# A change to a kernel

A Trainium2 kernel in raw Bass. Each change is traced through the code before it is run; then its result is given, and at the end why.

## The inputs

From the reference program:

~~~python
kernel_name = 'mk_adj_resnorm_d4_adj_r2_55eff1'
~~~

The reference program's inputs, by name, type and shape:

~~~text
x: float32 [128, 128, 256]
adj: float32 [128, 128, 128]
L0_gnn_W1: float32 [512, 256]
L0_gnn_b1: float32 [512]
L0_gnn_gamma: float32 [512]
L0_gnn_beta: float32 [512]
L0_gnn_W2: float32 [256, 512]
L0_gnn_b2: float32 [256]
L1_gnn_W: float32 [256, 512]
L2_gnn_W1: float32 [256, 256]
L2_gnn_b1: float32 [256]
L2_gnn_W2: float32 [256, 256]
L2_gnn_b2: float32 [256]
L2_gnn_W3: float32 [256, 256]
L2_gnn_b3: float32 [256]
L3_gnn_kernel: float32 [256, 256]
~~~

## The kernel

This version passes the check below. Parts that the changes do not touch are left out, as marked.

~~~python
from contextlib import ExitStack
import concourse.bass as bass
from concourse import mybir
F32 = mybir.dt.float32
F32R = mybir.dt.float32r
ALU = mybir.AluOpType
ACT = mybir.ActivationFunctionType
AX_X = mybir.AxisListType.X
LN_EPS = 1e-5
DEG_EPS = 1e-6
TINY = 1.1754944e-38
BANK = dict(R0=1, R1=0, Ax2=0, Tr=0, GP=4, H1=1, Gx=1, XAB=2, AXB=2, TK=2, H2=0, xT=4, P=4,
            H2W=6, H1W=6, G=(5, 7), AP3=7, Ax3=7, W2=2, BW=3)
BANKS = 8
BANK_OF = {
    ('G', 0): (2, 3), ('W2', 0): 0, ('Tr', 0): 1, ('G', 1): (4, 5), ('Gx', 0): 6, ('BW', 0): 7, ('R0', 0): 2,
    ('G', 2): (0, 1), ('Tr', 1): 3, ('R1', 0): 6, ('Gx', 1): 4, ('P', 0): 5, ('R0', 1): 2, ('Tr', 2): 4,
    ('R1', 1): 7, ('Gx', 2): 0, ('G', 3): (1, 2), ('P', 1): 5, ('GP', 0): 7, ('Tr', 3): 2, ('R1', 2): 3,
    ('xT', 0): 0, ('G', 4): (4, 5), ('XAB', 0): 6, ('GP', 1): 0, ('R0', 3): 3, ('AXB', 0): 4, ('P', 2): 6,
    ('Tr', 4): 1, ('xT', 1): 2, ('R1', 3): 3, ('XAB', 1): 4, ('P', 3): 2, ('H1', 0): 6, ('AXB', 1): 4,
    ('Gx', 4): 7, ('H1W', 0): 0, ('GP', 2): 6, ('H2', 0): 4, ('R0', 4): 5, ('R1', 4): 7, ('xT', 2): 1,
    ('G', 5): (2, 3), ('H2W', 0): 4, ('GP', 3): 6, ('H1', 1): 5, ('XAB', 2): 0, ('H1W', 1): 4, ('Tr', 5): 5,
    ('H2', 1): 7, ('P', 4): 0, ('H2W', 1): 4, ('Gx', 5): 2, ('Ax2', 2): 3, ('xT', 3): 5, ('TK', 0): 6,
    ('H1', 2): 2, ('XAB', 3): 3, ('GP', 4): 6, ('H1W', 2): 5, ('AXB', 3): 0, ('H2', 2): 2, ('TK', 1): 3,
    ('R0', 61): 5, ('G', 62): (6, 7), ('H2W', 58): 3, ('AP3', 58): 1, ('Tr', 62): 2, ('Ax2', 59): 5,
    ('xT', 60): 6, ('Gx', 62): 7, ('H1', 59): 3, ('XAB', 60): 4, ('R0', 62): 0, ('R1', 62): 1,
    ('G', 63): (6, 7), ('P', 61): 2, ('AXB', 60): 4, ('Gx', 63): 7, ('H2', 59): 1, ('P', 62): 2,
    ('GP', 61): 6, ('H2W', 59): 4, ('R0', 63): 5, ('Ax3', 58): 1, ('xT', 61): 7, ('R1', 63): 6,
    ('AP3', 59): 4, ('GP', 62): 5, ('H1', 60): 7, ('AXB', 61): 0, ('TK', 58): 6, ('P', 63): 2,
    ('H1W', 60): 4, ('H2', 60): 7, ('Ax2', 61): 6, ('Ax3', 59): 0, ('xT', 62): 1, ('H2W', 60): 4,
    ('H1', 61): 5, ('XAB', 62): 6, ('GP', 63): 2, ('AP3', 60): 3, ('TK', 59): 1, ('H1W', 61): 5,
    ('AXB', 62): 6, ('H2W', 61): 1, ('AXB', 63): 4, ('Ax3', 60): 0, ('Ax2', 62): 6, ('H1', 62): 2,
    ('TK', 60): 3, ('H1W', 62): 1, ('H2', 62): 4, ('Ax3', 61): 5, ('H1', 63): 6, ('H2W', 62): 2,
    ('TK', 61): 7, ('H1W', 63): 3, ('AP3', 62): 1, ('H2W', 63): 4, ('Ax3', 62): 6, ('AP3', 63): 5,
    ('TK', 63): 3,
}
FIRST, LAST = 7, 62
MASKED = 60
def build(nc, x, adjT, w1T, w2T, wab, v1, v2, v3, wk, columns, rows, eye, out):
    NP, C, GP_, D = x.shape
    DH = w1T.shape[2]
    KD, KH = D // C, DH // C
    assert (C, GP_, D, DH) == (128, 2, 256, 512) and NP % 2 == 0 and NP > 8
    with ExitStack() as ctx:
        def sb(name, shape, dt=F32):
            return ctx.enter_context(nc.sbuf_tensor(name, [C, *shape], dt))
        def hi_lo(name, shape):
            return [sb(f"{name}_hi", shape, F32R), sb(f"{name}_lo", shape, F32R)]
        def sem(name):
            return ctx.enter_context(nc.semaphore(name))
        psum = ctx.enter_context(nc.psum_tensor("psum", [C, BANKS, 512], F32))
        w2g = sb("w2g", [KH, D])
        w1T_s, w2c_s = hi_lo("w1T", [KD, DH]), hi_lo("w2c", [KH, D + 2])
        wab_s, wk_s = hi_lo("wab", [KD, 2 * D]), hi_lo("wk", [KD, D])
        v_s = [hi_lo(f"v{j}", [KD, D]) for j in range(3)]
        columns_s, rows_b = sb("columns", [3 * KH + 2 * KD]), sb("rows", [2, D])
        gamma_c, beta_c, b1_c = (columns_s[:, j * KH:(j + 1) * KH] for j in range(3))
        c1_c, c2_c = (columns_s[:, 3 * KH + j * KD:3 * KH + (j + 1) * KD] for j in range(2))
        b2half, c3_b = sb("b2half", [D]), rows_b[:, 1]
        beta_b, w2mean, betaW = sb("beta_b", [KH, C]), sb("w2mean", [D]), sb("betaW", [D])
        ones, ident = sb("ones", [C]), sb("ident", [C])
        eps_c = sb("eps_c", [1])
        RING = 4
        x_in = sb("x_in", [RING, 2, D])
        at_in = sb("at_in", [RING, 2, C])
        HT = sb("HT", [2, C], F32R)
        ht_count, be = sb("ht_count", [2]), sb("be", [2])
        be_inv, be_r, be_rest = sb("be_inv", [2]), sb("be_r", [2], F32R), sb("be_rest", [2])
        BH = sb("BH", [2, 2 * C + 2], F32R)
        dn_max, dn_inv, dinv = sb("dn_max", [2]), sb("dn_inv", [2]), sb("dinv", [2])
        Gl, Gd = sb("Gl", [2, C]), sb("Gd", [2, C])
        dinv_row = nc.dram_tensor("dinv_row", (C, 2), F32, kind="Internal").ap()
        dinv_b = sb("dinv_b", [C, 2])
        GT = [sb(f"GT{b}", [2, C]) for b in range(2)]
        GT_s = [hi_lo(f"GT{b}", [2, C]) for b in range(2)]
# ... lines 76 to 82 stand in the diff
        A = [hi_lo(f"A{b}", [2, C]) for b in range(RING)]
        A_f = [sb(f"A{b}_f", [2, C]) for b in range(RING)]
        degm, rdeg = sb("degm", [2]), sb("rdeg", [2])
        x1 = [sb(f"x1{b}", [2, D]) for b in range(2)]
        x1T = hi_lo("x1T", [KD, 2, C])
        xa, xbw = sb("xa", [2, D]), hi_lo("xbw", [2, D + 2])
        x2, x2c = sb("x2", [2, D]), [sb(f"x2c{b}", [2, D]) for b in range(2)]
        ax2 = hi_lo("ax2", [KD, 2, C])
        h1_f, h1_s, h1w = sb("h1_f", [KD, 2, C]), hi_lo("h1", [KD, 2, C]), sb("h1w", [2, D])
        h2_f, h2_s, h2w = sb("h2_f", [KD, 2, C]), hi_lo("h2", [KD, 2, C]), hi_lo("h2w", [2, D])
        x3 = sb("x3", [2, D])
        nz, nz_count, mask = sb("nz", [2, D]), sb("nz_count", [2]), sb("mask", [2])
        ax3 = hi_lo("ax3", [KD, 2, C])
        tk = sb("tk", [2, D])
        x4 = [sb(f"x4{b}", [2, D]) for b in range(2)]
        w1T_f = r_f[:].rearrange("p (k a) g c -> p k (a g c)", k=KD)
        wab_f = [h1_f[:].rearrange("p m g c -> p (m g c)"), h2_f[:].rearrange("p m g c -> p (m g c)")]
        v_f, wk_f = [x3[:], x4[0][:], x4[1][:]], tk[:]
        class Norm:
            def __init__(self, name, sums=True, lag=0, moments=None):
                if sums:
                    self.s = sb(f"{name}_s", [2, D])
                self.st, self.pad, self.lag = sb(f"{name}_st", [2, 6]), sb(f"{name}_pad", [1]), lag
                self.moments = sb(f"{name}_mv", [2, 2])
                if moments is not None:
                    self.in_psum = psum[:, moments, 0:4].rearrange("p (g t) -> p g t", g=2)
                self.std, self.rstd = sb(f"{name}_std", [2]), sb(f"{name}_rstd", [2])
                self.shift, self.shifted = sb(f"{name}_shift", [2]), sem(f"{name}_shifted")
                self.summed, self.stats = sem(f"{name}_summed"), sem(f"{name}_stats")
                self.varied, self.rooted = sem(f"{name}_varied"), sem(f"{name}_rooted")
                self.inverted, self.done = sem(f"{name}_inverted"), sem(f"{name}_done")
            def mv(self, p):
                return self.in_psum if self.lag and FIRST <= p + self.lag < LAST else self.moments
        n1, n2 = Norm("n1", sums=False), Norm("n2", lag=2, moments=BANK["H1W"])
        n3, n4 = Norm("n3", lag=4, moments=BANK["AP3"]), Norm("n4", lag=5, moments=BANK["H1"])
        w2T_f = [n3.s[:], n4.s[:]]
        eye_loaded, columns_loaded, rows_loaded, w2_loaded = (
            sem(s) for s in ("eye_loaded", "columns_loaded", "rows_loaded", "w2_loaded"))
        wab_loaded = [sem(f"wab_loaded{j}") for j in range(2)]
        v_loaded = [sem(f"v_loaded{j}") for j in range(4)]
        w1_loaded = [sem(f"w1_loaded{j}") for j in range(2)]
        table_loaded = sem("table_loaded")
        consts_step, beta_made, w1_hi, w1_lo, w2_scaled, w2_step = (
            sem(s) for s in ("consts_step", "beta_made", "w1_hi", "w1_lo", "w2_scaled", "w2_step"))
        betaW_made, wab_hi, wab_lo, v_hi, v_lo, b2_made = (
            sem(s) for s in ("betaW_made", "wab_hi", "wab_lo", "v_hi", "v_lo", "b2_made"))
        x_loaded, at_loaded = ([sem(f"{name}_loaded{j}") for j in range(RING)] for name in ("x", "at"))
        stored = [sem(f"stored{j}") for j in range(2)]
        pe_did = {s: sem(f"pe_{s}") for s in BANK}
        ht_made, ht_counted, be_max, be_made, be_hi, be_lo, bh_high, bh_made = (
            sem(s) for s in ("ht_made", "ht_counted", "be_max", "be_made", "be_hi", "be_lo", "bh_high", "bh_made"))
        dn_step, dinv_made, gl_made, gd_made = (sem(s) for s in ("dn_step", "dinv_made", "gl_made", "gd_made"))
        dinv_stored, dinv_spread = sem("dinv_stored"), sem("dinv_spread")
        w_hi, w_lo, gt_made, gx_hi, gx_lo = (sem(s) for s in ("w_hi", "w_lo", "gt_made", "gx_hi", "gx_lo"))
# ... lines 137 to 142 stand in the diff
        gt_hi, gt_lo = sem("gt_hi"), sem("gt_lo")
        a_hi, a_lo, a_copied = sem("a_hi"), sem("a_lo"), sem("a_copied")
        x1T_hi, x1T_lo = sem("x1T_hi"), sem("x1T_lo")
        xa_out, xbw_hi, xbw_lo = sem("xa_out"), sem("xbw_hi"), sem("xbw_lo")
        agg_made = sem("agg_made")
        x2c_made = sem("x2c_made")
        ax2_hi, ax2_lo = sem("ax2_hi"), sem("ax2_lo")
        h1_relu, h1_hi, h1_lo, h1w_out = (sem(s) for s in ("h1_relu", "h1_hi", "h1_lo", "h1w_out"))
        h2_relu, h2_hi, h2_lo, h2w_hi, h2w_lo = (sem(s) for s in ("h2_relu", "h2_hi", "h2_lo", "h2w_hi", "h2w_lo"))
        x3_nz, mask_made = sem("x3_nz"), sem("mask_made")
        tk_masked = sem("tk_masked")
        ax3_hi, ax3_lo, tk_relu = sem("ax3_hi"), sem("ax3_lo"), sem("tk_relu")
        def begun(pair):
            return pair >= 0
        def upto(pair):
            return min(pair, NP - 1) + 1
        def bank(stage, pair):
            return BANK_OF.get((stage, pair), BANK[stage])
        def in_loop(pair, lag):
            return FIRST <= pair + lag < LAST
        def spread(pair):
            return 16 * (pair - FIRST + 1)
        def turned(pair):
            return pair + 1 if pair < FIRST else FIRST + max(0, pair - LAST + 1)
        def inputs(p):
            return 16 * (p // RING + 1)
        def f(ap):
            return ap.bitcast(F32)
        def bc(ap, shape, axis):
            return ap.unsqueeze(axis).to_broadcast(shape)
        def low(e, dst, src, signal):
            return e.tensor_tensor(dst[1][:], src, f(dst[0][:]), ALU.subtract).then_inc(signal, 1)
        def low_r(e, p, h):
            e.wait_ge(r_hi[h], upto(p))
            if begun(p - 1):
                e.wait_ge(pe_did["P"], upto(p - 1))
            half = slice(2 * h, 2 * h + 2)
            e.tensor_tensor(r_s[1][:, half], r_f[:, half], f(r_s[0][:, half]), ALU.subtract).then_inc(r_lo[h], 1)
        def add_squares(e, p):
            e.wait_ge(sq_made, upto(p))
            if begun(p - 1):
                e.wait_ge(sq_sum, upto(p - 1))
            e.tensor_tensor(sq2[:], sq[:, 0:2], sq[:, 2:4], ALU.add).then_inc(sq_half, 1)
        def sum_squares(e, p):
            e.wait_ge(sq_half, upto(p))
            if begun(p - 1):
                e.wait_ge(pe_did["P"], upto(p - 1))
            e.tensor_tensor(sq1[:], sq2[:, 0], sq2[:, 1], ALU.add).then_inc(sq_sum, 1)
        def low_p(e, p):
            e.wait_ge(p_hi, upto(p))
            if begun(p - 1):
                e.wait_ge(pe_did["GP"], upto(p - 1))
            low(e, p_s, p_f[:], p_lo)
        def make_xb(e, p):
            e.wait_ge(b2_made, 1)
            e.wait_ge(x_loaded[p % RING], inputs(p))
            if begun(p - 1):
                e.wait_ge(n1.summed, upto(p - 1))
            e.tensor_tensor(xb[:], x_in[:, p % RING], bc(b2half[:], [C, 2, D], 1), ALU.add).then_inc(xb_made, 1)
# ... lines 202 to 212 left out
        def sum_n4(e, p):
            if p >= MASKED:
                e.wait_ge(tk_relu, upto(p))
                e.wait_ge(n4.done, upto(p - 1))
                e.tensor_tensor(n4.s[:], tk[:], x3[:], ALU.add).then_inc(n4.summed, 1)
            else:
                e.wait_ge(tk_masked, upto(p))
                e.tensor_tensor(n4.s[:], n4.s[:], x3[:], ALU.add).then_inc(n4.summed, 1)
        def low_w1(e, h):
            half = slice(h * 2 * C, (h + 1) * 2 * C)
# ... lines 223 to 240 left out
        def _(sp):
# ... lines 242 to 245 left out
            def input_free(p):
                sp.wait_ge(pe_did["Gx"], upto(p))
                sp.wait_ge(xb_made, upto(p))
                sp.wait_ge(pe_did["G"], upto(p))
# ... lines 250 to 259 left out
            def spread_dinv(p):
                sp.wait_ge(dinv_made, upto(p))
                if in_loop(p - 1, 0):
# ... lines 263 to 265 left out
                if in_loop(p - 1, 0):
                    sp.wait_ge(gt_made, upto(p - 1))
# ... lines 268 to 270 left out
            def load_w1(h):
                half = slice(h * 2 * C, (h + 1) * 2 * C)
# ... lines 273 to 278 left out
            def fill():
# ... lines 280 to 284 left out
                sp.dma_start(ident[:], eye).then_inc(eye_loaded, 16)
# ... lines 286 to 307 left out
            def body(n):
                if n + 2 < NP:
                    reload(n + 2)
                if n < LAST:
# ... lines 312 to 319 left out
        def _(pe):
            ALL = slice(None)
# ... lines 322 to 329 left out
                for t, ab in enumerate(terms):
                    a, b = ab
                    last = mm(o, a[state], b[1 - state], False, stop and t == len(terms) - 1)
                return last
            def part(s, *idx):
                return [s[0][idx], s[1][idx]]
            def cols(m):
                return slice(m * C, (m + 1) * C)
            def propagate_T(stage, p, state, adj):
                for m in range(KD):
                    for g in range(2):
                        last = mm(psum[:, bank(stage, p), (2 * m + g) * C:(2 * m + g + 1) * C],
                                  state[:, g, cols(m)], adj[:, g, :], True, True)
                last.then_inc(pe_did[stage], 1)
            def by_state(stage, p, stateT, w):
                return [(psum[:, bank(stage, p), g * D:(g + 1) * D],
                         [(part(stateT, ALL, m, g), part(w, ALL, m)) for m in range(KD)]) for g in range(2)]
            def G(p):
                pe.wait_ge(bh_made, upto(p))
                pe.wait_ge(w_lo, upto(p))
                for g in range(2):
                    last = mm(psum[:, bank("G", p)[g], 0:2 * C + 2], HT[:, g, :], BH[:, g, :], True, True)
                last.then_inc(pe_did["G"], 1)
            def Tr(p):
                if p == 0:
                    pe.wait_ge(eye_loaded, 16)
                pe.wait_ge(gd_made, upto(p))
                for g in range(2):
                    last = pe.transpose(psum[:, bank("Tr", p), cols(g)], Gd[:, g, :], ident[:])
                last.then_inc(pe_did["Tr"], 1)
            def Gx(p):
                pe.wait_ge(gt_made, upto(p))
                pe.wait_ge(x_loaded[p % RING], inputs(p))
                propagate_T("Gx", p, x_in[:, p % RING], GT[p % 2])
            def R(p, h):
                if p == 0:
                    pe.wait_ge(w1_lo, h + 1)
                outs = [(psum[:, bank(f"R{h}", p), (m % 2) * 2 * C:(m % 2 + 1) * 2 * C],
                         [(part(w1T_s, ALL, kk, cols(m)), part(gx, ALL, kk)) for kk in range(KD)])
                        for m in (2 * h, 2 * h + 1)]
                pe.wait_ge(gx_hi, upto(p))
                for j, (o, terms) in enumerate(outs):
                    early(o, terms, 0)
                    if j == 0:
                        pe.wait_ge(gx_lo, upto(p))
                    last = late(o, terms, 0)
                last.then_inc(pe_did[f"R{h}"], 1)
            def P(p, h):
                if p == 0 and h == 0:
                    pe.wait_ge(w2_step, 4)
                outs = [(psum[:, bank("P", p) + g, 0:D + 2],
                         [(part(r_s, ALL, m, g), part(w2c_s, ALL, m)) for m in (2 * h, 2 * h + 1)]) for g in range(2)]
                pe.wait_ge(r_hi[h], upto(p))
                for o, terms in outs:
                    early(o, terms, 1, start=h == 0)
                pe.wait_ge(r_lo[h], upto(p))
                for o, terms in outs:
# ... lines 387 to 392 stand in the diff
            def GP(p):
                outs = [(psum[:, bank("GP", p), g * D:(g + 1) * D],
                         [(part(GT_s[p % 2], ALL, g), part(p_s, ALL, g))]) for g in range(2)]
                pe.wait_ge(p_hi, upto(p))
                pe.wait_ge(gt_lo, upto(p))
                for j, (o, terms) in enumerate(outs):
                    early(o, terms, 0)
                    if j == 0:
                        pe.wait_ge(p_lo, upto(p))
                    last = late(o, terms, 0)
                last.then_inc(pe_did["GP"], 1)
            def xT(p):
                pe.wait_ge(n1.done, upto(p))
                for m in range(KD):
                    for g in range(2):
                        last = pe.transpose(psum[:, bank("xT", p), (2 * m + g) * C:(2 * m + g + 1) * C],
                                            x1[p % 2][:, g, cols(m)], ident[:])
                last.then_inc(pe_did["xT"], 1)
            def XAB(p):
                if p == 0:
                    pe.wait_ge(wab_lo, 2)
                outs = [(psum[:, bank("XAB", p) + g, :],
                         [(part(x1T, ALL, m, g), part(wab_s, ALL, m)) for m in range(KD)]) for g in range(2)]
                pe.wait_ge(x1T_hi, upto(p))
                for o, terms in outs:
                    early(o, terms, 1)
                pe.wait_ge(x1T_lo, upto(p))
                for o, terms in outs:
                    last = late(o, terms, 1)
                last.then_inc(pe_did["XAB"], 1)
            def AXB(p):
                outs = [(psum[:, bank("AXB", p) + g, 0:D + 2],
                         [(part(A[p % RING], ALL, g), part(xbw, ALL, g))]) for g in range(2)]
                pe.wait_ge(xbw_hi, upto(p))
                pe.wait_ge(a_hi, upto(p))
                pe.wait_ge(a_lo, upto(p))
                if bank("AXB", p) == bank("XAB", p):
                    pe.wait_ge(xbw_lo, upto(p))
                for o, terms in outs:
                    early(o, terms, 0)
                pe.wait_ge(xbw_lo, upto(p))
                for o, terms in outs:
                    last = late(o, terms, 0)
                last.then_inc(pe_did["AXB"], 1)
            def Ax2(p):
                pe.wait_ge(n2.done, upto(p))
                pe.wait_ge(a_copied, upto(p))
                propagate_T("Ax2", p, x2, A_f[p % RING])
            def H1(p):
                if p == 0:
                    pe.wait_ge(v_lo, 1)
                outs = [(psum[:, bank("H1", p), m * 2 * C:(m + 1) * 2 * C],
                         [(part(v_s[0], ALL, kk, cols(m)), part(ax2, ALL, kk)) for kk in range(KD)])
                        for m in range(KD)]
                pe.wait_ge(ax2_hi, upto(p))
                for j, (o, terms) in enumerate(outs):
                    early(o, terms, 0)
# ... lines 450 to 516 left out
            def fill():
                pe.wait_ge(consts_step, 1)
                keep_busy(BANKS - 1, 10)
                G(0)
                w2_columns()
                Tr(0)
                G(1)
                Gx(0)
                betaW_rows()
                pe.wait_ge(gd_made, 1)
# ... lines 527 to 529 left out
                G(2)
                Tr(1)
                pe.wait_ge(gx_lo, 1)
                R(0, 1)
                pe.wait_ge(gd_made, 2)
                Gx(1)
                pe.wait_ge(r_relu[1], 1)
                P(0, 0)
                pe.wait_ge(r_relu[0], 1)
                R(1, 0)
                P(0, 1)
                squares(0)
                pe.wait_ge(gx_lo, 2)
                Tr(2)
                pe.wait_ge(betaW_made, 1)
                R(1, 1)
                pe.wait_ge(gd_made, 3)
                Gx(2)
                pe.wait_ge(r_relu[0], 2)
                G(3)
                pe.wait_ge(p_made, 1)
                P(1, 0)
                pe.wait_ge(r_relu[1], 2)
                GP(0)
                pe.wait_ge(gd_made, 4)
                R(2, 0)
                P(1, 1)
                Tr(3)
# ... lines 558 to 566 left out
                G(4)
# ... lines 568 to 573 left out
                pe.wait_ge(gd_made, 5)
                AXB(0)
                pe.wait_ge(xbw_lo, 1)
                P(2, 0)
                P(2, 1)
                pe.wait_ge(gx_lo, 4)
                Tr(4)
# ... lines 581 to 591 left out
                P(3, 0)
# ... lines 593 to 596 left out
                P(3, 1)
# ... lines 598 to 612 left out
                G(5)
# ... lines 614 to 626 left out
                pe.wait_ge(gd_made, 6)
                AXB(2)
                pe.wait_ge(h1_relu, 2)
                Tr(5)
# ... lines 631 to 633 left out
                P(4, 0)
                P(4, 1)
# ... lines 636 to 671 left out
                G(6)
# ... lines 673 to 682 left out
                pe.wait_ge(gd_made, 7)
                AP3(2)
                pe.wait_ge(x1T_lo, 5)
                P(5, 0)
                P(5, 1)
                squares(5)
                pe.wait_ge(ax2_lo, 4)
                Tr(6)
# ... lines 691 to 703 left out
            def body(n):
# ... lines 705 to 710 left out
                G(n)
# ... lines 712 to 721 left out
                pe.wait_ge(gd_made, n + 1)
                AP3(n - 4)
                pe.wait_ge(x1T_lo, n - 1)
                pe.wait_ge(gd_made, n + 1)
                P(n - 1, 0)
                P(n - 1, 1)
# ... lines 728 to 741 left out
            def drain():
# ... lines 743 to 747 left out
                G(62)
# ... lines 749 to 755 left out
                Tr(62)
                pe.wait_ge(r_relu[0], 62)
                Ax2(59)
                pe.wait_ge(gd_made, 63)
# ... lines 760 to 772 left out
                G(63)
                pe.wait_ge(gt_hi, 63)
                pe.wait_ge(h1_relu, 60)
                P(61, 0)
                P(61, 1)
                squares(61)
                pe.wait_ge(r_relu[0], 63)
                Tr(63)
                pe.wait_ge(gd_made, 64)
# ... lines 782 to 787 left out
                P(62, 0)
                pe.wait_ge(h1w_out, 60)
                GP(61)
                P(62, 1)
# ... lines 792 to 817 left out
                P(63, 0)
                pe.wait_ge(n3.summed, 60)
                H1W(60)
                P(63, 1)
# ... lines 822 to 898 left out
            for n in range(FIRST, LAST):
# ... lines 900 to 902 left out
        def _(act):
# ... lines 904 to 940 left out
            def round_r(p, h):
                act.wait_ge(r_relu[h], upto(p))
                if begun(p - 1):
                    act.wait_ge(pe_did["P"], upto(p - 1))
# ... lines 945 to 957 left out
            def copy_GT(p):
                act.wait_ge(pe_did["Tr"], turned(p))
                if in_loop(p - 1, 0):
                    act.wait_ge(gt_made, upto(p - 1))
# ... lines 962 to 965 left out
                copy(GT[p % 2][:].rearrange("p a b -> p (a b)"),
                     psum[:, bank("Tr", p), 0:2 * C]).then_inc(gt_made, 1)
            def round_GT(p):
                if begun(p - 2):
                    act.wait_ge(pe_did["GP"], upto(p - 2))
                if in_loop(p, 0):
                    act.wait_ge(gt_made, upto(p))
                    copy(GT_s[p % 2][0][:], GT[p % 2][:]).then_inc(gt_hi, 1)
                    return
                copy(GT_s[p % 2][0][:].rearrange("p a b -> p (a b)"),
                     psum[:, bank("Tr", p), 0:2 * C]).then_inc(gt_hi, 1)
# ... lines 977 to 991 left out
            def square_mean(p):
                b = bank("P", p)
                act.wait_ge(pe_did["P"], upto(p))
                act.activation(h_mean2[:], psum[:, b:b + 2, D], ACT.Square, scale=1.0 / DH).then_inc(hm2, 1)
# ... lines 996 to 1064 left out
            def round_weights(p):
                act.wait_ge(at_loaded[p % RING], inputs(p))
                if begun(p - 1):
                    act.wait_ge(pe_did["G"], upto(p - 1))
# ... lines 1069 to 1074 left out
            def round_w1(h):
                half = slice(h * 2 * C, (h + 1) * 2 * C)
# ... lines 1077 to 1435 left out
            for n in range(FIRST, LAST):
# ... lines 1437 to 1439 left out
        def _(dve):
# ... lines 1441 to 1453 left out
                dve.memset(nm.pad[:], 0.0)
                if begun(p - 1):
                    dve.wait_ge(nm.rooted, upto(p - 1))
                for g in range(2):
                    last = dve.bn_aggr(nm.mv(p)[:, g, :], nm.st[:, g, :])
                last.then_inc(nm.varied, 1)
            def moments(nm, p):
                stats(nm, p)
                mean_var(nm, p)
            def invert(nm, p):
                dve.wait_ge(nm.rooted, upto(p))
                if begun(p - 1):
                    dve.wait_ge(nm.done, upto(p - 1))
                dve.reciprocal(nm.rstd[:], nm.std[:]).then_inc(nm.inverted, 1)
            def shift(nm, p):
                dve.wait_ge(nm.inverted, upto(p))
                dve.scalar_tensor_tensor(out=nm.shift[:], in0=nm.mv(p)[:, :, 0], scalar=-1.0, in1=nm.rstd[:],
                                         op0=ALU.mult, op1=ALU.mult).then_inc(nm.shifted, 1)
            def invert_shift(nm, p):
                invert(nm, p)
                shift(nm, p)
            def make_x1(p):
                invert(n1, p)
                if begun(p - 2):
                    dve.wait_ge(pe_did["xT"], upto(p - 2))
                    dve.wait_ge(n2.summed, upto(p - 2))
                dve.wait_ge(n1.inverted, upto(p))
                for g in range(2):
                    last = dve.tensor_scalar(x1[p % 2][:, g, :], sum_in_psum(p, g), n1.mv(p)[:, g, 0:1],
                                             n1.rstd[:, g:g + 1], ALU.subtract, ALU.mult)
                last.then_inc(n1.done, 1)
            def low_psum(stage, dst, high_made, signal, p):
                dve.wait_ge(high_made, upto(p))
                low(dve, dst, flat(bank(stage, p)), signal)
            def low_x1T(p):
                low_psum("xT", x1T, x1T_hi, x1T_lo, p)
            def low_h2w(p):
                low_psum("H2W", h2w, h2w_hi, h2w_lo, p)
            def low_ax2(p):
                low_psum("Ax2", ax2, ax2_hi, ax2_lo, p)
            def low_ax3(p):
                low_psum("Ax3", ax3, ax3_hi, ax3_lo, p)
            def low_gx(p):
                low_psum("Gx", gx, gx_hi, gx_lo, p)
            def low_xbw(p):
                dve.wait_ge(xbw_hi, upto(p))
                dve.wait_ge(xa_out, upto(p))
                b = bank("XAB", p)
                dve.tensor_tensor(xbw[1][:, :, 0:D], psum[:, b:b + 2, D:2 * D],
                                  f(xbw[0][:, :, 0:D]), ALU.subtract).then_inc(xbw_lo, 1)
            def count_nonzero(p):
                dve.wait_ge(n3.done, upto(p))
                if begun(p - 1):
                    dve.wait_ge(n4.summed, upto(p - 1))
                for g in range(2):
                    last = dve.tensor_scalar(nz[:, g, :], x3[:, g, :], 0.0, 0.0, ALU.not_equal, ALU.add,
                                             accum_out=nz_count[:, g:g + 1])
                last.then_inc(x3_nz, 1)
                dve.wait_ge(x3_nz, upto(p))
                dve.tensor_scalar(mask[:], nz_count[:], 0.0, None, ALU.is_gt).then_inc(mask_made, 1)
            def scale_G(p):
                b = bank("G", p)
                both = slice(b[0], b[1] + 1, b[1] - b[0])
                dn = psum[:, b[1], 2 * C + 2:2 * C + 4]
                dve.wait_ge(pe_did["G"], upto(p))
                dve.tensor_reduce(dn, psum[:, both, 2 * C:2 * C + 2], AX_X, ALU.add).then_inc(dn_step, 1)
                dve.wait_ge(dn_step, 3 * p + 1)
                dve.tensor_scalar(dn_max[:], dn, TINY, None, ALU.max).then_inc(dn_step, 1)
                dve.wait_ge(dn_step, 3 * p + 2)
                dve.reciprocal(dn_inv[:], dn_max[:]).then_inc(dn_step, 1)
                dve.wait_ge(dn_step, 3 * p + 3)
                if p > FIRST and in_loop(p - 1, 0):
                    dve.wait_ge(dinv_stored, spread(p - 1))
                dve.scalar_tensor_tensor(out=dinv[:], in0=dn, scalar=0.0, in1=dn_inv[:],
                                         op0=ALU.is_gt, op1=ALU.mult).then_inc(dinv_made, 1)
                if in_loop(p, 0):
                    if in_loop(p - 1, 0):
                        dve.wait_ge(gt_made, upto(p - 1))
                    else:
                        dve.wait_ge(pe_did["Tr"], turned(p - 1))
                    dve.tensor_reduce(Gd[:], psum[:, both, 0:2 * C].rearrange("p g (h c) -> p g c h", h=2),
                                      AX_X, ALU.add).then_inc(gd_made, 1)
                    return
                dve.wait_ge(dinv_made, upto(p))
                if begun(p - 1):
                    dve.wait_ge(pe_did["Tr"], turned(p - 1))
                if in_loop(p - 1, 0):
                    dve.wait_ge(gt_made, upto(p - 1))
                dve.tensor_tensor(Gl[:], psum[:, both, C:2 * C], bc(dinv[:], [C, 2, C], 2),
                                  ALU.mult).then_inc(gl_made, 1)
                dve.wait_ge(gl_made, turned(p))
                for g in range(2):
                    last = dve.scalar_tensor_tensor(out=Gd[:, g, :], in0=psum[:, b[g], 0:C],
                                                    scalar=dinv[:, g:g + 1], in1=Gl[:, g, :],
                                                    op0=ALU.mult, op1=ALU.add)
                last.then_inc(gd_made, 1)
            def count_edges(p):
                dve.wait_ge(at_loaded[p % RING], inputs(p))
                if begun(p - 1):
                    dve.wait_ge(pe_did["G"], upto(p - 1))
                dve.tensor_scalar(HT[:], at_in[:, p % RING], 0.0, None, ALU.not_equal).then_inc(ht_made, 1)
                dve.wait_ge(ht_made, upto(p))
                dve.tensor_reduce(ht_count[:], f(HT[:]), AX_X, ALU.add).then_inc(ht_counted, 1)
            def invert_edges(p):
                dve.wait_ge(ht_counted, upto(p))
                dve.tensor_scalar(be[:], ht_count[:], 1.0, None, ALU.max).then_inc(be_max, 1)
                dve.wait_ge(be_max, upto(p))
# ... lines 1561 to 1571 stand in the diff
                                         in1=eps_c[:].to_broadcast([C, 2]),
                                         op0=ALU.add, op1=ALU.max).then_inc(hve, 1)
            def make_p(p):
                b = bank("P", p)
                dve.wait_ge(hstd, upto(p))
                dve.reciprocal(h_rstd[:], h_std[:]).then_inc(hrstd, 1)
                if p == 0:
                    dve.wait_ge(betaW_made, 1)
                dve.wait_ge(hrstd, upto(p))
                if begun(p - 1):
                    dve.wait_ge(p_hi, upto(p - 1))
                    dve.wait_ge(p_lo, upto(p - 1))
                for g in range(2):
                    last = dve.scalar_tensor_tensor(out=p_f[:, g, :], in0=psum[:, b + g, 0:D],
                                                    scalar=h_rstd[:, g:g + 1], in1=betaW[:],
                                                    op0=ALU.mult, op1=ALU.add)
                last.then_inc(p_made, 1)
            def node_degree(p):
                b = bank("AXB", p)
                dve.wait_ge(pe_did["AXB"], upto(p))
                dve.tensor_scalar(degm[:], psum[:, b:b + 2, D], DEG_EPS, None, ALU.max).then_inc(deg_step, 1)
                dve.wait_ge(deg_step, 2 * p + 1)
                dve.reciprocal(rdeg[:], degm[:]).then_inc(deg_step, 1)
            def make_agg(p):
                b = bank("AXB", p)
                dve.wait_ge(xa_out, upto(p))
                dve.wait_ge(deg_step, 2 * p + 2)
                for g in range(2):
                    o = psum[:, b + g, 0:D]
                    last = dve.scalar_tensor_tensor(out=o, in0=o, scalar=rdeg[:, g:g + 1], in1=xa[:, g, :],
                                                    op0=ALU.mult, op1=ALU.add)
                last.then_inc(agg_made, 1)
            def sum_n2(p):
                b = bank("AXB", p)
                dve.wait_ge(agg_made, upto(p))
                if begun(p - 1):
                    dve.wait_ge(n2.done, upto(p - 1))
                dve.scalar_tensor_tensor(out=n2.s[:], in0=psum[:, b:b + 2, 0:D], scalar=0.0, in1=x1[p % 2][:],
                                         op0=ALU.max, op1=ALU.add).then_inc(n2.summed, 1)
            def sum_n1(p):
                dve.wait_ge(pe_did["GP"], upto(p))
                dve.wait_ge(xb_made, upto(p))
                dve.scalar_tensor_tensor(out=flat(bank("GP", p)),
                                         in0=xb[:].rearrange("p g d -> p (g d)"), scalar=2.0,
                                         in1=flat(bank("GP", p)), op0=ALU.mult,
                                         op1=ALU.add).then_inc(n1.summed, 1)
            def sum_n3(p):
                dve.wait_ge(pe_did["AP3"], upto(p))
                dve.wait_ge(x2c_made, upto(p))
                if begun(p - 1):
                    dve.wait_ge(n3.done, upto(p - 1))
                dve.tensor_tensor(n3.s[:].rearrange("p g d -> p (g d)"), flat(bank("AP3", p)),
                                  x2c[p % 2][:].rearrange("p g d -> p (g d)"), ALU.add).then_inc(n3.summed, 1)
            def scale_w2():
                dve.wait_ge(columns_loaded, 16)
                dve.wait_ge(w2_loaded, 16 * 2)
                for m in range(KH):
                    dve.tensor_scalar(w2g[:, m, :], w2T_f[m // 2][:, m % 2], gamma_c[:, m:m + 1], None,
                                      ALU.mult).then_inc(w2_scaled, 1)
            def mean_w2():
                dve.wait_ge(pe_did["W2"], 1)
                dve.tensor_scalar(w2mean[:], psum[:, bank("W2", 0), 0:D], 1.0 / DH, None, ALU.mult).then_inc(w2_step, 1)
# ... lines 1634 to 1655 left out
            def fill():
# ... lines 1657 to 1673 left out
                scale_G(0)
# ... lines 1675 to 1680 left out
                scale_G(1)
# ... lines 1682 to 1690 left out
                scale_G(2)
# ... lines 1692 to 1696 left out
                scale_G(3)
# ... lines 1698 to 1707 left out
                scale_G(4)
# ... lines 1709 to 1759 left out
                scale_G(5)
# ... lines 1761 to 1781 left out
                low_ax2(2)
                low_x1T(3)
                make_p(4)
                sum_n3(1)
                stats(n3, 1)
                mean_var(n3, 1)
                low_p(dve, 4)
                stats(n4, 0)
                invert(n3, 1)
                mean_var(n4, 0)
                shift(n3, 1)
                sum_n1(4)
                low_xbw(3)
                invert(n4, 0)
                shift(n4, 0)
                stats(n1, 4)
                node_degree(3)
                mean_var(n1, 4)
                make_agg(3)
                low_ax3(1)
                sum_n2(3)
                stats(n2, 3)
                mean_var(n2, 3)
                invert(n2, 3)
                shift(n2, 3)
                make_x1(4)
                count_nonzero(1)
                low_x1T(4)
                low_h2w(2)
                low_ax2(3)
                scale_G(6)
                count_edges(7)
                invert_edges(7)
                low_xbw(4)
                sum_n3(2)
                stats(n3, 2)
                mean_var(n3, 2)
                stats(n4, 1)
                invert(n3, 2)
                mean_var(n4, 1)
                shift(n3, 2)
                invert(n4, 1)
                shift(n4, 1)
                wide_var(5)
                make_p(5)
                node_degree(4)
                make_agg(4)
                sum_n2(4)
                low_ax3(2)
                stats(n2, 4)
                low_gx(6)
                mean_var(n2, 4)
                sum_n1(5)
                stats(n1, 5)
                mean_var(n1, 5)
                invert(n2, 4)
                shift(n2, 4)
# ... lines 1839 to 1848 stand in the diff
                low_xbw(n - 2)
                sum_n3(n - 4)
                moments(n3, n - 4)
                stats(n4, n - 5)
                invert(n3, n - 4)
                dve.wait_ge(h1_relu, n - 2)
                mean_var(n4, n - 5)
                shift(n3, n - 4)
                invert_shift(n4, n - 5)
                wide_var(n - 1)
                make_p(n - 1)
                node_degree(n - 2)
                make_agg(n - 2)
                sum_n2(n - 2)
                low_ax3(n - 4)
                stats(n2, n - 2)
                low_gx(n)
                dve.wait_ge(h1w_out, n - 2)
                mean_var(n2, n - 2)
                sum_n1(n - 1)
                moments(n1, n - 1)
                invert_shift(n2, n - 2)
            def drain():
                scale_G(62)
                low_h2w(58)
                make_x1(60)
                count_nonzero(57)
                low_ax2(59)
                count_edges(63)
                sum_n3(58)
                invert_edges(63)
                low_x1T(60)
                stats(n3, 58)
                low_gx(62)
                make_xb(dve, 61)
                add_squares(dve, 61)
                mean_var(n3, 58)
                scale_G(63)
                stats(n4, 57)
                low_xbw(60)
                invert(n3, 58)
                wide_var(61)
                make_p(61)
                shift(n3, 58)
                node_degree(60)
                low_p(dve, 61)
                make_agg(60)
                sum_n2(60)
                stats(n2, 60)
                mean_var(n2, 60)
                sum_n1(61)
                low_h2(dve, 59)
                stats(n1, 61)
                mean_var(n4, 57)
                mean_var(n1, 61)
                low_gx(63)
                invert(n2, 60)
# ... lines 1906 to 2034 left out
            for n in range(FIRST, LAST):
# ... lines 2036 to 2038 left out
        def _(pool):
# ... lines 2040 to 2045 left out
            def spread_high(p):
                pool.wait_ge(be_hi, upto(p))
                if begun(p - 1):
                    pool.wait_ge(pe_did["G"], upto(p - 1))
# ... lines 2050 to 2055 left out
            def scale_GT(p):
                pool.wait_ge(gd_made, upto(p))
                pool.wait_ge(dinv_spread, spread(p))
                pool.wait_ge(gt_made, upto(p - 1))
# ... lines 2060 to 2062 left out
                pool.tensor_tensor(GT[p % 2][:], Gd[:], dinv_b[:].rearrange("p c g -> p g c"), ALU.mult).then_inc(gt_made, 1)
            def low_GT(p):
                pool.wait_ge(gt_made, upto(p))
# ... lines 2066 to 2069 left out
            def make_x2c(p):
# ... lines 2071 to 2074 left out
                pool.tensor_tensor(x2c[p % 2][:], x2[:], bc(c3_b, [C, 2, D], 1), ALU.add).then_inc(x2c_made, 1)
# ... lines 2076 to 2214 left out
            for n in range(FIRST, LAST):
# ... lines 2216 to 2223 left out
    N, C, D = x.shape
# ... lines 2225 to 2250 left out
~~~

## The check

Each version is built for the chip and then run in the instruction-level simulator with its race detector on. The run must end, and the outputs must be finite and agree with the reference within bounds. A version can fail by a data race, a semaphore race, a deadlock, NaN or inf, wrong values, a read of memory that it has not written, or a refusal by the build. The simulator fills memory that was never written with NaN and refuses most reads of bytes that still belong to an earlier tile.

## Change 1, to the kernel above

~~~diff
--- before.py
+++ after.py
@@ -76,7 +76,7 @@
         gx = hi_lo("gx", [KD, 2, C])
         r_f, r_s = sb("r_f", [KH, 2, C]), hi_lo("r", [KH, 2, C])
         sq, sq2, sq1 = sb("sq", [KH, 2, C]), sb("sq2", [2, 2, C]), sb("sq1", [2, C])
-        h_mean2 = sb("h_mean2", [2])
+        h_mean2, h_sq = sb("h_mean2", [2]), sb("h_sq", [2])
         h_veps, h_std, h_rstd = sb("h_veps", [2]), sb("h_std", [2]), sb("h_rstd", [2])
         p_f, p_s = sb("p_f", [2, D]), hi_lo("p", [2, D])
         xb = sb("xb", [2, D])
@@ -137,6 +137,7 @@
         r_relu, r_hi = [sem(f"r_relu{j}") for j in range(2)], [sem(f"r_hi{j}") for j in range(2)]
         r_lo = [sem(f"r_lo{j}") for j in range(2)]
         sq_made, sq_half, sq_sum = sem("sq_made"), sem("sq_half"), sem("sq_sum")
+        sq_added = sem("sq_added")
         hm2, hv, hve, hstd, hrstd = (sem(s) for s in ("h_mean2", "h_var", "h_veps", "h_std", "h_rstd"))
         deg_step = sem("deg_step")
         p_made, p_hi, p_lo, xb_made = sem("p_made"), sem("p_hi"), sem("p_lo"), sem("xb_made")
@@ -387,6 +388,13 @@
                     late(o, terms, 1, stop=h == 1)
             def squares(p):
                 pe.wait_ge(sq_sum, upto(p))
+                if p + 1 < LAST:
+                    if p == 0:
+                        pe.wait_ge(eye_loaded, 16)
+                    for g in range(2):
+                        last = pe.transpose(psum[:, bank("P", p) + g, 3 * C:4 * C], sq1[:, g, :], ident[:])
+                    last.then_inc(pe_did["P"], 1)
+                    return
                 for g in range(2):
                     last = mm(psum[:, bank("P", p) + g, D + 2:D + 3], sq1[:, g, :], ones[:, 0:1], True, True)
                 last.then_inc(pe_did["P"], 1)
@@ -1561,11 +1569,21 @@
                 if begun(p - 1):
                     dve.wait_ge(bh_made, upto(p - 1))
                 dve.reciprocal(be_inv[:], be[:]).then_inc(be_made, 1)
+            def add_columns(p):
+                b = bank("P", p)
+                dve.wait_ge(pe_did["P"], upto(p))
+                if begun(p - 1):
+                    dve.wait_ge(hv, upto(p - 1))
+                dve.tensor_reduce(h_sq[:], psum[:, b:b + 2, 3 * C:4 * C], AX_X, ALU.add).then_inc(sq_added, 1)
             def wide_var(p):
                 b = bank("P", p)
+                if p + 1 < LAST:
+                    add_columns(p)
+                    dve.wait_ge(sq_added, upto(p))
                 h_var = psum[:, b:b + 2, D + 4]
                 dve.wait_ge(hm2, upto(p))
-                dve.scalar_tensor_tensor(out=h_var, in0=psum[:, b:b + 2, D + 2], scalar=1.0 / DH,
+                dve.scalar_tensor_tensor(out=h_var, in0=h_sq[:] if p + 1 < LAST else psum[:, b:b + 2, D + 2],
+                                         scalar=1.0 / DH,
                                          in1=h_mean2[:], op0=ALU.mult, op1=ALU.subtract).then_inc(hv, 1)
                 dve.wait_ge(hv, upto(p))
                 dve.scalar_tensor_tensor(out=h_veps[:], in0=h_var, scalar=LN_EPS,
@@ -1839,10 +1857,10 @@
             def body(n):
                 make_x1(n - 2)
                 count_nonzero(n - 5)
+                scale_G(n)
                 low_x1T(n - 2)
                 low_h2w(n - 4)
                 low_ax2(n - 3)
-                scale_G(n)
                 if n + 1 < NP:
                     count_edges(n + 1)
                     invert_edges(n + 1)
~~~

### Trace

1. Hunks in order.
- Hunk 1: new SBUF tensor `h_sq`, [128, 2] fp32.
- Hunk 2: new semaphore `sq_added`.
- Hunk 3: for `p + 1 < LAST` (p = 0..60), `squares(p)` issues two `pe.transpose` of `sq1[:, g, :]` into `psum[:, bank("P", p) + g, 384:512]` in place of the one-column matmuls at `D + 2`; `pe_did["P"]` still rises once.
- Hunk 4: new `add_columns(p)` on DVE reduces those columns into `h_sq` and raises `sq_added`; `wide_var(p)` reads `h_sq` for p ≤ 60.
- Hunk 5: in DVE `body(n)`, `scale_G(n)` moves ahead of `low_x1T(n - 2)`, `low_h2w(n - 4)`, `low_ax2(n - 3)`.

2. Arithmetic. The old `mm(o, sq1[:, g, :], ones[:, 0:1])` contracts over the partitions k of `sq1`: out[c] = Σ_k sq1[k, g, c]. The transpose gives T[c, k] = sq1[k, g, c], and the reduce along X gives Σ_k T[c, k] on partition c. The sum is the same. Input [128, 2, 128] reduces to [128, 2], the shape of `h_sq`.

3. Columns and legality. `P` writes columns 0:258, `h_var` sits at `D + 4` = 260, `square_mean` reads 256. The transposes fill 384:512, all 128 partitions, ending at the bank edge, so the reduce reads only written bytes. fp32 transpose with `ident` into PSUM, and a DVE reduce with one PSUM input, are legal operands. `ident` is covered by `pe.wait_ge(eye_loaded, 16)` at p = 0. The transposes follow `P(p, 1)`, whose `late` carries `stop=h == 1`, so no later matmul accumulates on cleared bits. A `G(n)` into bank 5 uses columns 0:258, and `dn` uses `b[1]`, columns 258:260; neither meets 384:512.

4. Counts. `pe_did["P"]` gets one increment per pair on either branch. `sq_added` rises once per p in 0..60, so `dve.wait_ge(sq_added, upto(p))` asks for p + 1 with p + 1 increments issued: 1 at p = 0, 61 at p = 60. For p = 61..63 both `squares` and `wide_var` take the old path under the same test. Overwrite of `h_sq` is closed by `dve.wait_ge(hv, upto(p - 1))`. Overwrite of `sq1` is closed by `pe_did["P"], upto(p - 1)` in `sum_squares`.

5. Who touches the P banks after `pe_did["P"]`? ScalarE runs `square_mean(p)`: `act.wait_ge(pe_did["P"], upto(p))`, then reads `psum[:, b:b + 2, D]` and raises `hm2`. In the passing code the first DVE access to these banks stood behind `dve.wait_ge(hm2, upto(p))`. Now `add_columns(p)` comes before that wait and holds only `pe_did["P"], upto(p)` and `hv, upto(p - 1)`. At p = 0, b = 5: ScalarE reads banks 5, 6 column 256 while DVE reads banks 5, 6 columns 384:512, both released by `pe_did["P"]` = 1. At p = 30, b = 4: banks 4, 5, released by the value 31. `hv` = 30 speaks of pair 29 only. No printed line orders the two reads. The Trainium skill, PSUM — Partial Sum Buffer, states that two engines on the same bank and quadrant collide, a ScalarE read against a VectorE read included, even at disjoint columns. All four quadrants are in use here. This is an unordered pair of accesses to one bank, for every p from 0 to 60.

6. Could the neighbours on DVE order it indirectly? In `body(n)` the calls before `wide_var(n - 1)` wait on `h1_relu` and on `nm.rooted`, raised by ScalarE. If `square_mean(n - 1)` stood ahead of one of those producers, an order might arise. The ScalarE schedule is left out. The printed lines show no such order, and it would have to hold for all 61 pairs, including the hand-ordered fill.

7. Hunk 5, deadlock. `scale_G(n)` waits `pe_did["G"]` = n + 1 now before `x1T_lo`, `h2w_lo` and `ax2_lo` are raised for this trip. Does `G(n)` depend on them? `G(n)` waits `bh_made` and `w_lo`; `bh_made` is made from `count_edges(n)` and `invert_edges(n)` of trip n − 1. `pe.wait_ge(x1T_lo, n - 1)` is printed after `G(n)`. PE lines 705 to 710, ahead of `G(n)`, are left out, so a wait there on `h2w_lo` or `ax2_lo` cannot be confirmed or excluded. The printed order shows no cycle.

8. Hunk 5, banks. In the loop G = (5, 7), xT = 4, H2W = 6, Ax2 = 0, P = 4 and 5, AP3 = 7. `scale_G(n)` reads banks 5 and 7 after `pe_did["G"]`. The next PE writers, `AP3(n - 4)` and `P(n - 1, 0)`, stand behind `pe.wait_ge(gd_made, n + 1)`, which `scale_G(n)` still raises on its last read. Bank 4 is released by its own `pe.wait_ge(x1T_lo, n - 1)`. One question stays: did `gd_made` = n + 1 also stand for the earlier issue of `low_h2w(n - 4)` (bank 6) and `low_ax2(n - 3)` (bank 0)? After the move `gd_made` says nothing of them. The next writers of banks 0 and 6 (`R1`, `H2`, `H1W`) and their waits fall in PE lines left out.

9. Hunk 5, SBUF. `Gd` is overwritten only after `gt_made, upto(p - 1)`, or for n = 7 after `pe_did["Tr"], turned(6)` = 7. `dinv` waits `dinv_stored, spread(p - 1)`: 16 at n = 8, 864 at n = 61. `dn_step` runs 3p + 1..3p + 3, with `scale_G` still called in pair order: 22..24 at n = 7, 184..186 at n = 61. These waits travel with the function, so the move leaves them intact. `dn_max` and `dn_inv` reuse is chained through `dn_step` as before and a full trip apart.

10. Space. `h_sq` adds 8 bytes per partition before padding and one semaphore; the growth is small.

11. Weighing. Values, counts and operand rules close (steps 2 to 4). Hunk 5 shows no fault in the printed lines, with open points in omitted PE lines that would be met at n = 7 at the earliest. The fault that the printed lines show is step 5: the DVE reduce of `add_columns` and the ScalarE read of `square_mean` on the same PSUM banks with nothing between them, first met at p = 0 in banks 5 and 6. The forecast is a data race in the form of a PSUM bank conflict.

Verdict before the run: it fails with a data race (chance of passing: 33 in 100).

### Result

The version failed with a data race.

~~~text
PsumBankConflict: PSUM bank conflict (core 0): Activation READ(psum) and the earlier DVE READ(psum) both use PSUM bank 5, partitions 0-31, and nothing orders them: the earlier instruction is DVE instruction #67 and engine Activation is only synchronized with DVE instructions through #58.
Prior Instruction I-21259 : DVE TensorReduce wait:S[pe_P]>=1 out=[dt.float32@h_sq_set:[[2, 128], [1, 2]]] in=[dt.float32@psum_set+2944:[[4096, 128], [512, 2], [1, 128]]] op=AluOpType.add axis=AxisListType.X  update:S[sq_added]++1
Current Instruction I-14335 : ACT Activation wait:S[pe_P]>=1 out=[dt.float32@h_mean2_set:[[2, 128], [1, 2]]] in=[dt.float32@psum_set+2816:[[4096, 128], [512, 2]], 0, 0.001953125, 0] func=ActivationFunctionType.Square  update:S[h_mean2]++1
  F
~~~

## Trying a fix

Step 5 of the trace found this fault. DVE instruction #67, `I-21259`, is the `add_columns(0)` reduce into `h_sq`; `I-14335` is the `square_mean(0)` read. Both wait only on `pe_P` >= 1 and share bank 5. The reduce needs the `hm2` wait before it.

~~~diff
--- before.py
+++ after.py
@@ -1578,9 +1578,9 @@
             def wide_var(p):
                 b = bank("P", p)
+                dve.wait_ge(hm2, upto(p))
                 if p + 1 < LAST:
                     add_columns(p)
                     dve.wait_ge(sq_added, upto(p))
                 h_var = psum[:, b:b + 2, D + 4]
-                dve.wait_ge(hm2, upto(p))
                 dve.scalar_tensor_tensor(out=h_var, in0=h_sq[:] if p + 1 < LAST else psum[:, b:b + 2, D + 2],
                                          scalar=1.0 / DH,
~~~

`hm2` is raised by the ScalarE read itself, so every reduce for pairs 0 to 60 now follows that read, in both banks. The count stays `upto(p)`, no space is added, and `square_mean` waits on nothing that the reduce makes, so no new cycle appears. The remaining risk is the moved `scale_G(n)`: a left-out PE wait could have relied on `gd_made` to cover `low_h2w` or `low_ax2`. The printed lines show no such fault, so a pass is more likely. Chance of passing: 70 in 100.

The patched version passed the check.

The run confirms that the moved `hm2` wait cures the fault: each `add_columns` reduce now starts after its pair's `square_mean` read. The patched version was not run on a chip. The patch gives up only the overlap of that reduce with the ScalarE read and keeps the change whole. The moved `scale_G(n)` ran in the same passing version, but no run tested that hunk alone.

## Why change 1 failed

The rule comes from the Trainium skill, PSUM — Partial Sum Buffer: two engines may not access one bank and quadrant at once, and neither disjoint columns nor reading alone lifts it.

Before the change, `dve.wait_ge(hm2, upto(p))` in `wide_var` preceded the first printed DVE read of the pair's `P` output in these banks.

A chip would be harmed whenever the two reads overlap: the same page reports `PSUM_COLLISION`, status 1004, and wrong data for colliding readers.

The trace in hindsight. Step 5 decided it, and it holds for p = 0.

Step 6 left open whether the omitted ScalarE schedule orders the pair. The message settles this for p = 0: it does not. Step 5's extension to every p from 0 to 60 rests on that omitted schedule, and no run tested it beyond the first conflict.

Step 7 gives no source for `w_lo`, which is raised in left-out lines. Steps 7 and 8 left doubts about the moved `scale_G(n)`. The first run stopped before they could be met; the patched version keeps the move and passed, so the check found neither a deadlock nor a bank conflict there. It also bears out the operands of step 3, the values and counts of steps 2 and 4, and the space of step 10.

To carry over. When a change adds an access to a PSUM bank that another engine also reads or writes in the same 32-partition quadrant, check that a semaphore orders the two accesses, in either direction. A wait by both engines on the same TensorE semaphore does not order them. Disjoint columns and read-only access do not lift the bank rule.
